# A change to a kernel

A Trainium2 kernel in raw Bass. Each change is traced through the code before it is run; then its result is given, and at the end why.

## The inputs

From the reference program:

~~~python
kernel_name = 'mk_gps_d2_gnn_r8_f89f3c'
~~~

The reference program's inputs, by name, type and shape:

~~~text
x: float32 [1250, 512]
src: int32 [21250]
dst: int32 [21250]
edge_weight: float32 [21250]
L0_gnn_Wp0: float32 [512, 512]
L0_gnn_bp0: float32 [512]
L0_gnn_Wl0: float32 [512, 512]
L0_gnn_bl0: float32 [512]
L0_gnn_Wr0: float32 [512, 512]
L0_gnn_g0: float32 [512]
L0_gnn_be0: float32 [512]
L0_gnn_Wp1: float32 [512, 512]
L0_gnn_bp1: float32 [512]
L0_gnn_Wl1: float32 [512, 512]
L0_gnn_bl1: float32 [512]
L0_gnn_Wr1: float32 [512, 512]
L0_gnn_g1: float32 [512]
L0_gnn_be1: float32 [512]
L0_gnn_Wp2: float32 [512, 512]
L0_gnn_bp2: float32 [512]
L0_gnn_Wl2: float32 [512, 512]
L0_gnn_bl2: float32 [512]
L0_gnn_Wr2: float32 [512, 512]
L0_mix_Wq: float32 [512, 512]
L0_mix_bq: float32 [512]
L0_mix_Wk: float32 [512, 512]
L0_mix_bk: float32 [512]
L0_mix_Wv: float32 [512, 512]
L0_mix_bv: float32 [512]
L0_mix_Wo: float32 [512, 512]
L0_mix_bo: float32 [512]
L0_mix_W1: float32 [512, 256]
L0_mix_b1: float32 [256]
L0_mix_W2: float32 [256, 512]
L0_mix_b2: float32 [512]
L0_mix_g1: float32 [512]
L0_mix_be1: float32 [512]
L0_mix_g2: float32 [512]
L0_mix_be2: float32 [512]
L0_ffn_Wg: float32 [512, 8]
L0_ffn_W1: float32 [8, 512, 256]
L0_ffn_b1: float32 [8, 256]
L0_ffn_W2: float32 [8, 256, 512]
L0_ffn_b2: float32 [8, 512]
L1_gnn_Wm: float32 [512, 256]
L1_gnn_bm: float32 [256]
L1_gnn_W1: float32 [512, 128]
L1_gnn_b1: float32 [128]
L1_gnn_gamma: float32 [128]
L1_gnn_beta: float32 [128]
L1_gnn_W2: float32 [128, 512]
L1_gnn_b2: float32 [512]
L1_mix_W_qkv: float32 [1536, 512]
L1_mix_W_proj: float32 [512, 512]
L1_mix_b_proj: float32 [512]
L1_ffn_Wr_sp: float32 [512, 8]
L1_ffn_br_sp: float32 [8]
L1_ffn_Wr_fq: float32 [512, 8]
L1_ffn_br_fq: float32 [8]
L1_ffn_Ws1: float32 [512, 256]
L1_ffn_bs1: float32 [256]
L1_ffn_Ws2: float32 [256, 512]
L1_ffn_bs2: float32 [512]
L1_ffn_W1_sp: float32 [8, 512, 256]
L1_ffn_b1_sp: float32 [8, 256]
L1_ffn_W2_sp: float32 [8, 256, 512]
L1_ffn_b2_sp: float32 [8, 512]
L1_ffn_W1_fq: float32 [8, 512, 256]
L1_ffn_b1_fq: float32 [8, 256]
L1_ffn_W2_fq: float32 [8, 256, 512]
L1_ffn_b2_fq: float32 [8, 512]
~~~

## The kernel

This version passes the check below. Parts that the changes do not touch are left out, as marked.

~~~python
from contextlib import ExitStack
import numpy as np
import concourse.bass as bass
from concourse import mybir
ALU = mybir.AluOpType
ACT = mybir.ActivationFunctionType
F32 = mybir.dt.float32
F32R = mybir.dt.float32r
BF16 = mybir.dt.bfloat16
I32 = mybir.dt.int32
I16 = mybir.dt.int16
X_AXIS = mybir.AxisListType.X
N = 1250
D = 512
TP = 125
NT = N // TP
KC = D // 128
# ... lines 18 to 73 left out
DENSE = ([("turn", t) for t in range(4)] + [("q", i) for i in range(2)] + [("turn", t) for t in range(4, 8)]
         + [("q", i) for i in range(2, 5)] + [("turn", t) for t in range(8, NT)] + [("q", i) for i in range(5, 12)]
         + all_of("k", NT) + all_of("v", NT) + [("kv", 0), ("ks", 0)])
DJ = {name: j for j, name in enumerate(DENSE)}
DENSE_BANK = [4 + i % 4 if kind == "turn" else i % 4 if kind == "q" else 7 for kind, i in DENSE]
# ... lines 79 to 82 left out
MORE = 1
LEAST = VIS + MORE
# ... lines 85 to 123 left out
def program(nc, A, out):
    ctx = ExitStack()
    with ctx:
# ... lines 127 to 158 left out
        V = sb("V", [128, 4, 512])
        rows = sb("rows", [128, NROW, D])
        home_bc = -(-nc.sbuf_base // 32) * 32
        BC = sb("BC", [128, 2, N + 2])[:, :, 0:N]
# ... lines 163 to 211 left out
        s80 = [sm(80) for _ in range(5)]
# ... lines 213 to 233 left out
        pick = nc.alloc_sbuf_tensor_at("pick", [128, NT, 24], F32R, offset=home_small + 4 * LG0, align_bytes=16)
        heavy_idx = mtop[0:TP, 0:NT].bitcast(I32)
        x_late = [at(AT_Q, (NT - 1) * D)[0:TP, :].rearrange("p (t d) -> p t d", d=D)[:, t, :] for t in range(NT - 1)]
        x_late += [V[0:TP, 3, :]]
        mu = mv[0:TP, :].rearrange("p (t two) -> p t two", two=2)[:, :, 0]
        var = mv[0:TP, :].rearrange("p (t two) -> p t two", two=2)[:, :, 1]
        logits_T = BC[0:8, 0, :]
        heavy_raw = BC[0:16, 0, 0:N // 2].bitcast(I16)
        heavy_top = nc.alloc_sbuf_tensor_at("heavy_top", [128, N], F32R, offset=home_bc, align_bytes=16)
        heavy_c = nc.alloc_sbuf_tensor_at("heavy_c", [128, N], F32R, offset=home_bc + 4 * (N + 2), align_bytes=16)
        tri0 = BC[0:TP, 1, 400:400 + TP]
        lgs2 = V[:, 2, 0:128]
        b2f = V[:, 3, :]
        MfA = A3[0:TP, :].rearrange("p (t d) -> p t d", t=NT)
        MfB = R1[0:TP, 0:NT * 256].rearrange("p (t d) -> p t d", t=NT)
        hg = A3[0:TP, 0:NT * 128].rearrange("p (t d) -> p t d", t=NT)
        flat = rows[:, :, :].rearrange("p s d -> p (s d)")
        xrow = [flat[:, D + D * i:D + D * i + D] for i in range(4)]
        iota128 = rows[0:TP, 2, 0:ST]
        xsT = [V[:, i, :].rearrange("p (k e) -> p k e", k=KC) for i in range(2)]
        hs = [wraw[:, FF * i:FF * i + FF] for i in range(2)]
        hT = [wraw[:, 2 * FF + FF * i:3 * FF + FF * i].rearrange("p (k e) -> p k e", k=2) for i in range(2)]
        ysb = [wraw[:, 4 * FF:4 * FF + D], wraw[:, 4 * FF + D:4 * FF + 2 * D], V[:, 3, :]]
        b1e = V[0:E, 2, :]
        b2e = rows[0:E1 + 1, 0, :]
        _bc = [0]
        def bc(k):
            a = BC[:, 0, _bc[0]:_bc[0] + k]
            _bc[0] += k
            return a
        tri = bc(TP)[0:TP, :]
        k128 = bc(NT)
        t8 = bc(E * E).rearrange("p (e f) -> p e f", e=E)
        i17 = bc(NS)
        pcol = bc(1)
        ntile = bc(E1)
        stile = bc(E1)
        etile = bc(E1)
        cnt16 = bc(E1)
        nk = bc(E1 * NT).rearrange("p (g k) -> p g k", k=NT)
        pp = bc(E1 * E).rearrange("p (g e f) -> p g e f", g=2, e=E)
        cmpE = bc(2 * NS * E).rearrange("p (g i e) -> p g i e", g=2, i=NS)
        exf = bc(2 * NS)
        exi = bc(2 * NS).bitcast(I32)
        ohx = bc(2 * NS)
        slotf = bc(2 * NT)
        sloti = bc(2 * NT).bitcast(I32)
        wk = bc(160)
        backi = bc(2 * NS).bitcast(I32)
        mgate = bc(2 * NS)
        itok = bc(NT)
        assert _bc[0] <= N
        _pk = [AT_R1 + 1384]
        def pk(k):
            a = arena[0:TP, _pk[0]:_pk[0] + k]
            _pk[0] += k
            return a
        oh_place = pk(2 * NT * ST).rearrange("p (g t e) -> p g t e", g=2, t=NT)
        tile_picks = pk(2 * NT * 2 * NS).rearrange("p (g t e) -> p g t e", g=2, t=NT)
        oh_tile = pk(2 * NT * NS).rearrange("p (g t e) -> p g t e", g=2, t=NT)
        tile_f, place_f = pk(2 * NT), pk(2 * NT)
        tile_i = pk(2 * NT).bitcast(I32)
        assert _pk[0] <= AT_R2
        blkQ = small[:, LG0:LG0 + 160].rearrange("p (c m) -> p c m", c=KC)
        blkK = small[:, LG0 + 160:LG0 + 320].rearrange("p (c m) -> p c m", c=KC)
        spread = [V[:, i, 0:KC * WIDE].rearrange("p (c m) -> p c m", c=KC) for i in range(2)]
        head_of = [HL[0:WIDE, 0, 512 * i:512 * i + 512].rearrange("p (c e) -> p c e", c=KC) for i in range(2)]
        shift = mtop[0:40, 16:19]
        esum = mtop[32:40, 0:3]
        etot = mtop[32:40, 3:4]
        slab_home = [at(AT_Q, NT * 500), A1[:, 0:NT * 500], A2[:, 0:NT * 500]]
        def slab_of(i):
            return slab_home[i][0:TP, :].rearrange("p (t e) -> p t e", t=NT)
        wst = [R1[0:TP, NT * 128 * i:NT * 128 * (i + 1)].rearrange("p (t e) -> p t e", t=NT) for i in range(2)]
        wtst = [R1[:, NT * 128 * (2 + i):NT * 128 * (2 + i) + N] for i in range(2)]
        _g = [AT_XX]
        def gr(k, p=128):
            a = arena[0:p, _g[0]:_g[0] + k]
            _g[0] += k
            return a
# ... lines 314 to 323 stand in the diff
        exw = gr(NCH, TP)
        hbf = [gr(NCH // 2, TP).bitcast(BF16) for _ in range(3)]
        assert _g[0] <= AT_ZERO
        dstf = V[0:TP, 1, 176:176 + NCH]
        ew = BC[0:TP, 0, 0:NCH]
        srcf = BC[0:TP, 0, 176:176 + NCH]
        blkf = BC[0:TP, 0, 352:352 + NCH]
        blki = BC[0:TP, 0, 528:528 + NCH].bitcast(I32)
        iota_d = BC[:, 0, 704:704 + BW]
        iota_b = BC[:, 0, 736:736 + NB]
        iota_c = BC[:, 0, 776:780]
        smw = BC[:, 0, 780:784]
        mm2 = BC[:, 0, 784:788]
        bnd_a = BC[:, 0, 800:800 + 2 * NB].rearrange("p (i b) -> p i b", i=2)
        bnd_b = BC[:, 0, 880:880 + 2 * NB].rearrange("p (i b) -> p i b", i=2)
        bnd_v = BC[:, 1, 0:4 * NB].rearrange("p (i b two) -> p i b two", i=2, two=2)
        bnd_c = BC[:, 1, 160:161]
        bnd_f = BC[0:1, 1, 164:164 + 2 * NB].rearrange("p (b two) -> p b two", two=2)
        bnd_i = BC[0:1, 1, 246:246 + 2 * NB].bitcast(I32)
        sm_b = BC[0:TP, 0, 788:789]
        rs = small[0:TP, LG0 + 160:LG0 + 160 + NG * NT].rearrange("p (g t) -> p g t", g=NG)
        rm = small[0:TP, LG0 + 260:LG0 + 260 + NG * NT].rearrange("p (g t) -> p g t", g=NG)
        kvx = BC[:, 0, 0:KC * 130].rearrange("p (c h e) -> p c h e", c=KC, h=2)
        ktot = V[0:TP, 0, :]
        slab_loaded = [sem(f"slab_loaded{i}") for i in range(3)]
        ew_turned = sem("ew_turned")
        ew_top = sem("ew_top")
        ew_spread = sem("ew_spread")
        dst_loaded = sem("dst_loaded")
        src_loaded = sem("src_loaded")
        ew_loaded = sem("ew_loaded")
        ew_max = sem("ew_max")
        cnt_copied = sem("cnt_copied")
        w_reduced = sem("w_reduced")
        xn_stored = sem("xn_stored")
        xn_loaded = sem("xn_loaded")
        wt_stored = [sem(f"wt_stored{i}") for i in range(2)]
        dve_seq = sem("dve_seq")
        pool_seq = sem("pool_seq")
        consts_ready = sem("consts_ready")
        w_loaded = sem("w_loaded")
        w_ready = sem("w_ready")
        w_used = sem("w_used")
        rows_loaded = sem("rows_loaded")
        x_in = [sem(f"x_in{i}") for i in range(2)]
        x_var = sem("x_var")
        x_std = sem("x_std")
        x_scaled = sem("x_scaled")
        x_normed = sem("x_normed")
        x_high = sem("x_high")
        wgl_ready = sem("wgl_ready")
        cols_loaded = sem("cols_loaded")
        exp_done = sem("exp_done")
        dn_full = sem("dn_full")
        dn_free = sem("dn_free")
        e_relu = sem("e_relu")
        e_exp = sem("e_exp")
        staged = sem("staged")
        staged_out = [sem(f"staged_out{i}") for i in range(2)]
        kv_loaded = sem("kv_loaded")
        ktot_added = sem("ktot_added")
        base_summed = sem("base_summed")
        at_full = sem("at_full")
        at_eps = sem("at_eps")
        at_rows = sem("at_rows")
        at_turned = sem("at_turned")
        at_high = sem("at_high")
        at_low = sem("at_low")
        counts_topped = sem("counts_topped")
        out_stored = sem("out_stored")
        oh_ready = sem("oh_ready")
        oh_used = sem("oh_used")
        more_ready = sem("more_ready")
        more_used = sem("more_used")
        bounds_ready = sem("bounds_ready")
        pre_ready = sem("pre_ready")
        blk_full = sem("blk_full")
        turn_full = sem("turn_full")
        turn_free = sem("turn_free")
        wst_stored = [sem(f"wst_stored{i}") for i in range(2)]
        h_low_ready = sem("h_low_ready")
        h_high_ready = sem("h_high_ready")
        heavy_idx_ready = sem("heavy_idx_ready")
        heavy_scattered = sem("heavy_scattered")
        heavy_loaded = sem("heavy_loaded")
        heavy_ready = sem("heavy_ready")
        counts_rounded = sem("counts_rounded")
        row_in = [sem(f"row_in{i}") for i in range(NROW)]
        row_turn = {name: [r for r in STREAM_ROWS if ROW_SLOT[r] == ROW_SLOT[name]].index(name) + 1 for name in STREAM_ROWS}
        var_ready = sem("var_ready")
        std_ready = sem("std_ready")
        shift_scale_ready = sem("shift_scale_ready")
        normed_rows = sem("normed_rows")
        cols_high = sem("cols_high")
        hidden_high = sem("hidden_high")
        hidden_low = sem("hidden_low")
        agg_high = sem("agg_high")
        agg_low = sem("agg_low")
        relu_ready = sem("relu_ready")
        acc_ready = sem("acc_ready")
        acc_stored = [sem(f"acc_stored{g}") for g in range(3)]
        acc_loaded = sem("acc_loaded")
        x_loaded = sem("x_loaded")
        base_loaded = sem("base_loaded")
        b2_loaded = sem("b2_loaded")
        twos_ready = sem("twos_ready")
# ... lines 430 to 1185 left out
        def stream_dve(dve, n, own, settle, row, heads, per_head):
            def stats(src, t):
                own(dve.bn_stats(bnst[0:TP, 6 * t:6 * t + 6], src))
            def spreads(g):
# ... lines 1190 to 1194 left out
                dve.sem_inc(var_ready, 1)
                own(dve.tensor_scalar(u10[0:TP, t0:t1], var[:, t0:t1], LN_EPS, None, ALU.add))
            def scales(site, g):
# ... lines 1198 to 1208 left out
                if site in SHIFTED:
                    own(dve.scalar_tensor_tensor(nbias[0:TP, t0:t1], mu[:, t0:t1], -1.0, r, ALU.mult, ALU.mult))
                    settle()
                    dve.sem_inc(shift_scale_ready, 1)
# ... lines 1213 to 1472 left out
            dve.sem_inc(top_ready, 1)
# ... lines 1474 to 1527 left out
            def shift_out(i):
# ... lines 1529 to 1531 left out
                dve.sem_inc(shift_ready, 1)
# ... lines 1533 to 1553 left out
            dve.sem_inc(heads_spread, 1)
# ... lines 1555 to 1603 left out
            dve.sem_inc(kvb_ready, 1)
# ... lines 1605 to 1749 left out
            dve.sem_inc(onehot_ready, 1)
# ... lines 1751 to 1796 left out
            for g in range(2):
# ... lines 1798 to 1800 left out
                dve.sem_inc(picks_ready, 1)
# ... lines 1802 to 1813 left out
            dve.sem_inc(tile_experts, 1)
            def add_shared(t):
                o = mx_wait(dve, ("sd", t))
                dve.tensor_tensor(R2t[:, t, :], o[0:TP, :], R2t[:, t, :], ALU.add).then_inc(mx_sem(("sd", t)), 1)
                mx_evacuated(dve, ("sd", t))
                dve.sem_inc(base_ready, 1)
            rows_normed(dve, 7, NT)
            for g in range(2):
                add_shared(2 * g)
                add_shared(2 * g + 1)
                o = mx_wait(dve, ("inv", g))
                dve.tensor_scalar(backi[:, NS * g:NS * g + NS], o[:, 0:NS], -1.0, float(N), ALU.mult, ALU.add)\
                    .then_inc(back_ready, 1)
                dve.tensor_copy(mgate[:, NS * g:NS * g + NS], o[:, NS:2 * NS]).then_inc(mx_sem(("inv", g)), 1)
            for t in range(4, NT):
                add_shared(t)
        def load_bounds(eng, regs, g):
            eng.reg_load(regs, bnd_i[0:1, 8 * g:8 * g + 8])
            return [(eng.snap(regs[2 * i], min_val=0, max_val=NCH - LEAST), eng.snap(regs[2 * i + 1], min_val=LEAST, max_val=NCH))
                    for i in range(4)]
        def graph_pe(pe, n, unit, unit_done, v4):
            pe.wait_ge(ew_max, 1)
            pe.transpose(ps[0:1, 6, 0:TP], smw[0:TP, 0:1], ident[0:TP, 0:TP]).then_inc(ew_turned, 1)
            pe.wait_ge(bounds_ready, 1)
            pe.transpose(ps[0:128, 0, 0:TP], dstf[:, 0:128], ident[0:TP, 0:TP])
            pe.transpose(ps[0:NCH - 128, 1, 0:TP], dstf[:, 128:NCH], ident[0:TP, 0:TP]).then_inc(turn_full, 1)
            pe.wait_ge(ew_top, 1)
            pe.matmul(ps[0:TP, 7, 0:2], lhsT=ones2[0:1, 0:1].to_broadcast([1, TP]), rhs=smw[0:1, 2:4], start=True, stop=True,
                      skip_group_check=True).then_inc(ew_spread, 1)
            pe.wait_ge(bounds_ready, 2)
            pe.transpose(ps[0:2 * NB, 2, 0:128], bnd_v[:, 0, :, :].rearrange("p b two -> p (b two)"), ident[:, :])
            pe.transpose(ps[0:2 * NB, 2, 128:NCH],
                         bnd_v[0:NCH - 128, 1, :, :].rearrange("p b two -> p (b two)"),
                         ident[0:NCH - 128, 0:NCH - 128]).then_inc(turn_full, 1)
            pe.wait_ge(bounds_ready, 3)
            pe.transpose(ps[0:1, 3, 0:2 * NB], bnd_c[0:2 * NB, 0:1], ident[0:2 * NB, 0:2 * NB]).then_inc(turn_full, 1)
            def dense_bank(name):
                j = DJ[name]
                b = DENSE_BANK[j]
                if b in DENSE_BANK[:j]:
                    pe.wait_ge(dn_free, j - DENSE_BANK[:j][::-1].index(b))
                return ps[:, b, :]
            def dense_rows(name, t, Hw, Lw):
                o = dense_bank(name)[0:TP, :]
                s = slice(TP * t, TP * t + TP)
                for k in range(KC):
                    pe.matmul(o, lhsT=X0H[:, k, s], rhs=Hw[:, k, :], start=k == 0, stop=False, skip_group_check=True)
                    pe.matmul(o, lhsT=X0H[:, k, s], rhs=Lw[:, k, :], start=False, stop=False, skip_group_check=True)
                    last = pe.matmul(o, lhsT=X0L[:, k, s], rhs=Hw[:, k, :], start=False, stop=k == KC - 1,
                                     skip_group_check=True)
                last.then_inc(dn_full, 1)
            def dense_cols(i, Hw, Lw):
                c0, w = CH[i // KC]
                f = slice(128 * (i % KC), 128 * (i % KC) + 128)
                o = dense_bank(("q", i))[:, 0:w]
                for k in range(KC):
                    pe.matmul(o, lhsT=Hw[:, k, f], rhs=X0H[:, k, c0:c0 + w], start=k == 0, stop=False,
                              skip_group_check=True)
                    pe.matmul(o, lhsT=Lw[:, k, f], rhs=X0H[:, k, c0:c0 + w], start=False, stop=False,
                              skip_group_check=True)
                    last = pe.matmul(o, lhsT=Hw[:, k, f], rhs=X0L[:, k, c0:c0 + w], start=False, stop=k == KC - 1,
                                     skip_group_check=True)
                last.then_inc(dn_full, 1)
            def turn_x(t):
                pe.wait_ge(x_normed, t + 1)
                o = dense_bank(("turn", t))
                for k in range(KC):
                    last = pe.transpose(o[:, TP * k:TP * k + TP], R1t[:, t, 128 * k:128 * k + 128], ident[0:TP, 0:TP])
                last.then_inc(dn_full, 1)
            for t in range(4):
                turn_x(t)
            weights = [v4(w) for w in unit()]
            pe.wait_ge(bounds_ready, 4)
            for name in DENSE[4:NT + 12]:
                if name[0] == "turn":
                    turn_x(name[1])
                else:
                    pe.wait_ge(dn_free, DJ[("turn", GROUPS[name[1] // KC][-1])] + 1)
                    dense_cols(name[1], *weights)
            unit_done()
            pe.wait_ge(pre_ready, 1)
# ... lines 1895 to 1900 stand in the diff
                if b == 6:
                    pe.wait_ge(turn_free, q)
                elif i == 2:
                    pe.wait_ge(turn_free, q - 1)
                for t in range(4 * i, min(4 * i + 4, NT)):
                    last = pe.transpose(ps[:, b, TP * (t - 4 * i):TP * (t - 4 * i) + TP], wst[g % 2][:, t, :],
                                        ident[0:TP, 0:TP])
                last.then_inc(turn_full, 1)
            def kv_part(t):
                pe.wait_ge(kv_loaded, 32 * (t + 1))
                if t == 0:
                    pe.wait_ge(dn_free, DJ[("v", NT - 1)] + 1)
                for c in range(KC):
                    f = slice(128 * c, 128 * c + 128)
                    last = pe.matmul(ps[:, 7, f], lhsT=K0t[:, t, f], rhs=R2t[:, t, f], start=t == 0 and c == 0,
                                     stop=t == NT - 1, skip_group_check=True)
                if t == NT - 1:
                    last.then_inc(dn_full, 1)
            def key_sums():
                pe.wait_ge(dn_free, DJ[("kv", 0)] + 1)
                pe.wait_ge(ktot_added, NT)
                for c in range(KC):
                    last = pe.matmul(ps[:, 7, 2 * c:2 * c + 2], lhsT=ktot[:, 128 * c:128 * c + 128], rhs=ones2[0:TP, :],
                                     start=True, stop=True, skip_group_check=True)
                last.then_inc(dn_full, 1)
            for b in range(NB):
                if b % 4 == 0:
                    bounds = load_bounds(pe, regs, b // 4)
                lo, hi = bounds[b % 4]
                if b < 2:
                    pe.wait_ge(dn_free, DJ[("q", (10, 11)[b])] + 1)
                else:
                    pe.wait_ge(w_reduced, b - 1)
                def visit(buffer, c, start):
                    for t in range(NT):
                        last = pe.matmul(ps[:, 3 * (b % 2) + t // 4, 128 * (t % 4):128 * (t % 4) + 128],
                                         lhsT=buffer[:, 128 * t:128 * t + 128], rhs=pre_flat[:, bass.ds(c * 128, 128)],
                                         start=(start and t % 4 == 0), stop=False, skip_group_check=True)
                    return last
                for i in range(VIS):
                    pe.wait_ge(oh_ready, VIS * b + i + 1)
                    visit(oh[i], lo + i, i == 0).then_inc(oh_used, 1)
# ... lines 1943 to 1950 stand in the diff
                    if kind == "kv":
                        kv_part(t)
                    elif kind == "ks":
                        key_sums()
                    else:
                        if t == 0:
                            weights = [v4(w) for w in unit()]
                        dense_rows((kind, t), t, *weights)
                        if t == NT - 1:
                            unit_done()
                if b >= 5 and b % 4:
                    turn_part((b - 5) // 4, (b - 5) % 4, 6)
            def attend(t):
                b = (6, 0)[t % 2]
                if t == 0:
                    pe.wait_ge(dn_free, len(DENSE))
                    pe.wait_ge(turn_free, 3 * (NG - 1))
                elif t == 1:
                    pe.wait_ge(w_reduced, NB - 1)
                else:
                    pe.wait_ge(at_rows, t - 1)
                for c in range(KC):
                    last = pe.matmul(ps[0:TP, b + c // 2, 130 * (c % 2):130 * (c % 2) + 130],
                                     lhsT=q_part(c)[:, TP * t:TP * t + TP], rhs=kvx[:, c, :, :].rearrange("p h e -> p (h e)"),
                                     start=True, stop=True, skip_group_check=True)
                last.then_inc(at_full, 1)
            def turn_rows(t):
                pe.wait_ge(at_rows, t + 1)
                if t >= 2:
                    pe.wait_ge(at_low, t - 1)
                elif t == 1:
                    pe.wait_ge(w_reduced, NB)
                for k in range(KC):
                    last = pe.transpose(ps[:, 2 + t % 2, TP * k:TP * k + TP], K0t[:, t, 128 * k:128 * k + 128],
                                        ident[0:TP, 0:TP])
                last.then_inc(at_turned, 1)
            attend(0)
            attend(1)
            for t in range(NT):
                turn_rows(t)
                if t + 2 < NT:
                    attend(t + 2)
            for i in range(3):
                turn_part(NG - 1, i, LAST_TURN[i])
        def graph_dve(dve, n, own, settle, row):
            def bounds_to_registers():
                dve.wait_ge(turn_full, 3)
                at_row = ps[0:1, 3, 0:2 * NB].rearrange("p (b two) -> p b two", two=2)
                dve.tensor_scalar(bnd_f[:, :, 0], at_row[:, :, 0], -1.0, float(NCH), ALU.mult, ALU.add).then_inc(dve_seq, 1)
                n.seq += 1
                dve.wait_ge(dve_seq, n.seq)
                dve.tensor_scalar(bnd_f[:, :, 0], bnd_f[:, :, 0], float(NCH - LEAST), None, ALU.min).then_inc(dve_seq, 1)
                n.seq += 1
                dve.wait_ge(dve_seq, n.seq)
                dve.tensor_scalar(bnd_f[:, :, 1], bnd_f[:, :, 0], float(LEAST), None, ALU.add).then_inc(dve_seq, 1)
                n.seq += 1
                dve.wait_ge(dve_seq, n.seq)
                dve.tensor_tensor(bnd_f[:, :, 1], bnd_f[:, :, 1], at_row[:, :, 1], ALU.max).then_inc(dve_seq, 1)
                n.seq += 1
                dve.wait_ge(dve_seq, n.seq)
                dve.tensor_copy(bnd_i, bnd_f.rearrange("p b two -> p (b two)")).then_inc(bounds_ready, 1)
            def q_out(i):
                c0, w = CH[i // KC]
                dve.wait_ge(e_exp, i + 1)
                dve.scalar_tensor_tensor(q_part(i % KC)[:, c0:c0 + w], ps[:, DENSE_BANK[DJ[("q", i)]], 0:w],
                                         bq_more[:, i % KC:i % KC + 1], V[:, i % 4, 0:w], ALU.add, ALU.max)\
                    .then_inc(dn_free, 1)
            def dense_row(kind, t):
                j = t if kind == "k" else NT + t
                dve.wait_ge(dn_full, DJ[(kind, t)] + 1)
                row_ready(dve, "b" + kind)
                if j >= 2:
                    dve.wait_ge(staged_out[j % 2], 16 * (j // 2))
                else:
                    dve.wait_ge(e_exp, 12)
                    dve.wait_ge(dn_free, DJ[("q", 11)] + 1)
                dve.tensor_tensor(V[0:TP, 2 * (j % 2), :], ps[0:TP, 7, :], row("b" + kind), ALU.add).then_inc(dn_free, 1)
                if kind == "v":
                    dve.wait_ge(dn_free, DJ[(kind, t)] + 1)
                    dve.sem_inc(staged, 1)
            def key_out(t):
                dve.wait_ge(e_exp, 12 + t + 1)
                v = V[0:TP, 2 * (t % 2), :]
                dve.scalar_tensor_tensor(v, v, 1.0, V[0:TP, 2 * (t % 2) + 1, :], ALU.add, ALU.max).then_inc(staged, 1)
            def kv_out():
                dve.wait_ge(dn_full, DJ[("kv", 0)] + 1)
                dve.tensor_tensor(kvx[:, :, :, 0:64], ps[:, 7, :].rearrange("p (c h e) -> p c h e", c=KC, h=2),
                                  mask_p[:, :].rearrange("p (h e) -> p h e", h=2).unsqueeze(1).to_broadcast([128, KC, 2, 64]),
                                  ALU.mult).then_inc(dn_free, 1)
            def key_sums_out():
                dve.wait_ge(dn_full, DJ[("ks", 0)] + 1)
                dve.tensor_tensor(kvx[:, :, :, 64:65].rearrange("p c h o -> p c (h o)"),
                                  ps[:, 7, 0:2 * KC].rearrange("p (c two) -> p c two", two=2),
                                  mask_p[:, :].rearrange("p (h e) -> p h e", h=2)[:, :, 0].unsqueeze(1)
                                  .to_broadcast([128, KC, 2]), ALU.mult).then_inc(dn_free, 1)
            sraw, draw = V[0:TP, 0, 0:NCH].bitcast(I32), V[0:TP, 1, 0:NCH].bitcast(I32)
            sizes = (128, NCH - 128)
            dve.wait_ge(ew_loaded, 16)
            dve.tensor_reduce(smw[0:TP, 0:1], ew, X_AXIS, ALU.max).then_inc(ew_max, 1)
            dve.wait_ge(dst_loaded, 16)
            dve.tensor_copy(dstf, draw).then_inc(bounds_ready, 1)
            own(dve.tensor_scalar(blki, draw, 5, None, ALU.logical_shift_right))
            dve.wait_ge(src_loaded, 16)
            own(dve.tensor_copy(srcf, sraw))
# ... lines 2055 to 2061 stand in the diff
            settle()
            dve.wait_ge(consts_ready, CONSTS)
            dve.wait_ge(ew_turned, 1)
            own(dve.tensor_reduce(smw[0:1, 1:2], ps[0:1, 6, 0:TP], X_AXIS, ALU.max))
            settle()
            dve.tensor_scalar(smw[0:1, 2:4], smw[0:1, 1:2].to_broadcast([1, 2]), 0.0, -1.0, ALU.max, ALU.mult)\
                .then_inc(ew_top, 1)
            dve.wait_ge(turn_full, 1)
            for h, k in enumerate(sizes):
                own(dve.tensor_reduce(mm2[0:k, 2 * h:2 * h + 1], ps[0:k, h, 0:TP], X_AXIS, ALU.min))
                own(dve.tensor_reduce(mm2[0:k, 2 * h + 1:2 * h + 2], ps[0:k, h, 0:TP], X_AXIS, ALU.max))
            settle()
            for h, k in enumerate(sizes):
                own(dve.tensor_scalar(bnd_a[0:k, h, :], iota_b[0:k, :], mm2[0:k, 2 * h + 1:2 * h + 2], None, ALU.is_le))
                own(dve.tensor_scalar(bnd_b[0:k, h, :], iota_b[0:k, :], float(BW - 1), mm2[0:k, 2 * h:2 * h + 1],
                                      ALU.add, ALU.is_ge))
            settle()
            for h, k in enumerate(sizes):
                own(dve.tensor_tensor(bnd_a[0:k, h, :], bnd_a[0:k, h, :], bnd_b[0:k, h, :], ALU.mult))
            settle()
            for h, k in enumerate(sizes):
                for w in range(2):
                    own(dve.tensor_scalar(bnd_v[0:k, h, :, w], bnd_a[0:k, h, :], iota_c[0:k, 2 * h + w:2 * h + w + 1], None,
                                          ALU.mult))
            settle()
            dve.sem_inc(bounds_ready, 1)
            own(dve.tensor_tensor(pre[:, 0:NCH, 0, :], iota_d[0:TP, :].unsqueeze(1).to_broadcast([TP, NCH, BW]),
                                  dlow.unsqueeze(2).to_broadcast([TP, NCH, BW]), ALU.is_equal))
            dve.wait_ge(turn_full, 2)
            dve.tensor_reduce(bnd_c[0:2 * NB, 0:1], ps[0:2 * NB, 2, 0:NCH], X_AXIS, ALU.max).then_inc(bounds_ready, 1)
            for t in range(NT):
                if t % 5 == 0:
                    dve.wait_ge(x_in[t // 5], 16)
                own(dve.bn_stats(bnst[0:TP, 6 * t:6 * t + 6], R1t[:, t, :]))
            settle()
            for t in range(NT):
                own(dve.bn_aggr(mv[0:TP, 2 * t:2 * t + 2], bnst[0:TP, 6 * t:6 * t + 6]))
            settle()
            dve.sem_inc(x_var, 1)
            own(dve.tensor_scalar(u10[0:TP, :], var, LN_EPS, None, ALU.add))
            bounds_to_registers()
            dve.wait_ge(x_std, 1)
            own(dve.reciprocal(rstd[0:TP, :], std[0:TP, :]))
            settle()
            own(dve.tensor_tensor(t10[0:TP, :], rstd[0:TP, :], rstd[0:TP, :], ALU.mult))
            settle()
            own(dve.scalar_tensor_tensor(t10[0:TP, :], u10[0:TP, :], -0.5, t10[0:TP, :], ALU.mult, ALU.mult))
            settle()
            own(dve.scalar_tensor_tensor(rstd[0:TP, :], t10[0:TP, :], 1.5, rstd[0:TP, :], ALU.add, ALU.mult))
            settle()
            own(dve.scalar_tensor_tensor(nbias[0:TP, :], mu, -1.0, rstd[0:TP, :], ALU.mult, ALU.mult))
            settle()
            dve.sem_inc(x_scaled, 1)
            def turn_low(t):
                s = slice(TP * t, TP * t + TP)
                dve.wait_ge(x_high, t + 1)
                dve.tensor_tensor(X0L[:, :, s], ps[:, DENSE_BANK[DJ[("turn", t)]], 0:TP * KC]
                                  .rearrange("p (k e) -> p k e", k=KC), X0H[:, :, s].bitcast(F32), ALU.subtract)\
                    .then_inc(dn_free, 1)
            def weighted_part(i):
                own(dve.tensor_copy(hbf[i], exw))
                settle()
                if i < 2:
                    own(dve.tensor_tensor(exw, exw, hbf[i], ALU.subtract))
                own(dve.tensor_tensor(pre[:, 0:NCH, 1 + i, :], pre[:, 0:NCH, 0, :],
                                      hbf[i].unsqueeze(2).to_broadcast([TP, NCH, BW]), ALU.mult))
                settle()
            dve.wait_ge(exp_done, 2)
            weighted_part(0)
            dve.wait_ge(cols_loaded, 32)
            own(dve.tensor_scalar(bq_less, cols[:, COLS["bq"]:COLS["bq"] + 4], -1.0, None, ALU.mult))
            own(dve.tensor_scalar(bq_more, cols[:, COLS["bq"]:COLS["bq"] + 4], 1.0, None, ALU.add))
            settle()
            dve.wait_ge(exp_done, 3)
            dve.tensor_tensor(wgL[:, :, :], wg[:, :].rearrange("p (k e) -> p k e", k=KC), wgH[:, :, :].bitcast(F32),
                              ALU.subtract).then_inc(wgl_ready, 1)
            for j, (kind, i) in enumerate(DENSE[0:NT + 12]):
                if kind == "turn":
                    turn_low(i)
                else:
                    q_out(i)
                if (kind, i) in (("turn", 3), ("turn", 7)):
                    weighted_part(1 + (i == 7))
                    if i == 7:
                        dve.sem_inc(pre_ready, 1)
            dve.wait_ge(bounds_ready, 4)
# ... lines 2148 to 2153 stand in the diff
                if b == 0:
                    dve.wait_ge(xn_stored, 16)
                if b % 4 == 0 and g >= 2:
                    dve.wait_ge(wst_stored[g % 2], 16 * (g // 2))
                    dve.wait_ge(turn_full, 3 + 3 * (g - 1))
                o = ps[0:TP, 3 * (b % 2):3 * (b % 2) + 3, :].rearrange("p m e -> p (m e)")[:, 0:128 * NT]
                dve.tensor_reduce(wst[g % 2][:, :, BW * (b % 4):BW * (b % 4) + BW],
                                  o.rearrange("p (t a e) -> p t e a", a=4, e=BW)[:, :, :, 1:4], X_AXIS, ALU.add)\
                    .then_inc(w_reduced, 1)
                if b % 4 == 3:
                    dve.wait_ge(w_reduced, b + 1)
                    own(dve.tensor_reduce(rs[:, g, :], wst[g % 2], X_AXIS, ALU.add))
                    own(dve.tensor_reduce(rm[:, g, :], CT[:, :, 128 * g:128 * g + 128], X_AXIS, ALU.max))
            for b in range(NB):
                if b % 4 == 0:
                    bounds = load_bounds(dve, regs, b // 4)
                lo, hi = bounds[b % 4]
                def one_hot(buffer, c):
                    return dve.tensor_scalar(buffer, iota_s[0:TP, :], srcx[:, bass.ds(c, 1)], -float(BLK * b),
                                             ALU.subtract, ALU.is_equal)
                for i in range(VIS):
                    if b >= 1:
                        dve.wait_ge(oh_used, VIS * (b - 1) + i + 1)
                    one_hot(oh[i], lo + i).then_inc(oh_ready, 1)
# ... lines 2178 to 2185 stand in the diff
                        dense_row(kind, t)
                    elif kind == "ks":
                        key_sums_out()
                    elif t == NT - 1:
                        kv_out()
                if b - 2 in IN_LOOP and IN_LOOP[b - 2][0] == "k":
                    key_out(IN_LOOP[b - 2][1])
                if b >= 1:
                    read_block(b - 1)
            read_block(NB - 1)
            def attended(t):
                dve.wait_ge(at_eps, t + 1)
                own(dve.reciprocal(s80[1][0:TP, 8 * t:8 * t + 8], s80[0][0:TP, 8 * t:8 * t + 8]))
                settle()
                b = (6, 0)[t % 2]
                o = ps[0:TP, b:b + 2, 0:260].rearrange("p m (h e) -> p m h e", e=65)
                dve.tensor_tensor(K0t[:, t, :].rearrange("p (m h e) -> p m h e", m=2, h=4), o[:, :, :, 0:64],
                                  s80[1][0:TP, 8 * t:8 * t + 8].rearrange("p (m h) -> p m h", m=2).unsqueeze(3)
                                  .to_broadcast([TP, 2, 4, 64]), ALU.mult).then_inc(at_rows, 1)
            def attended_low(t):
                s = slice(TP * t, TP * t + TP)
                dve.wait_ge(at_high, t + 1)
                dve.tensor_tensor(XL[:, :, s], ps[:, 2 + t % 2, 0:TP * KC].rearrange("p (k e) -> p k e", k=KC),
                                  XH[:, :, s].bitcast(F32), ALU.subtract).then_inc(at_low, 1)
            for t in range(NT):
                attended(t)
                if t >= 1:
                    attended_low(t - 1)
            attended_low(NT - 1)
            settle()
            own(dve.tensor_reduce(rsum[0:TP, :], rs.rearrange("p g t -> p t g"), X_AXIS, ALU.add))
            own(dve.tensor_reduce(wtop[0:TP, 0:NT], rm.rearrange("p g t -> p t g"), X_AXIS, ALU.max))
            settle()
            own(dve.tensor_scalar(wtop[0:TP, NT:2 * NT], wtop[0:TP, 0:NT], 4096.0, None, ALU.is_gt))
            own(dve.tensor_scalar(t10[0:TP, :], rsum[0:TP, :], EPS, None, ALU.add))
            own(dve.tensor_scalar(valid[0:TP, :], rsum[0:TP, :], 0.0, None, ALU.is_gt))
            settle()
            dve.sem_inc(counts_topped, 1)
            own(dve.reciprocal(rinv[0:TP, :], t10[0:TP, :]))
            settle()
        def graph_act(act, n):
            act.dma_start(ew, A["ew"]).then_inc(ew_loaded, 16)
            act.dma_start(R1t[:, 5:NT, :], A["x"][:, 5:NT, :]).then_inc(x_in[1], 16)
            act.dma_start(cols[:, :], A["cols"]).then_inc(cols_loaded, 16)
            act.dma_start(wg[:, :], A["wg"]).then_inc(cols_loaded, 16)
            act.wait_ge(consts_ready, CONSTS)
            act.wait_ge(ew_spread, 1)
            act.activation(sm_b, ps[0:TP, 7, 0:1], ACT.Copy).then_inc(exp_done, 1)
            act.wait_ge(exp_done, 1)
            act.activation(exw, ew, ACT.Exp, bias=sm_b).then_inc(exp_done, 1)
            act.wait_ge(cols_loaded, 32)
            act.activation(wgH[:, :, :], wg[:, :].rearrange("p (k e) -> p k e", k=KC), ACT.Copy).then_inc(exp_done, 1)
            act.wait_ge(x_var, 1)
            act.activation(std[0:TP, :], var, ACT.Sqrt, bias=lneps[0:TP, :]).then_inc(x_std, 1)
            act.wait_ge(x_scaled, 1)
            def norm_x(t):
                act.activation(R1t[:, t, :], R1t[:, t, :], ACT.Identity, bias=nbias[0:TP, t:t + 1],
                               scale=rstd[0:TP, t:t + 1]).then_inc(x_normed, 1)
            def turn_high(t):
                j = DJ[("turn", t)]
                act.wait_ge(dn_full, j + 1)
                act.activation(X0H[:, :, TP * t:TP * t + TP],
                               ps[:, DENSE_BANK[j], 0:TP * KC].rearrange("p (k e) -> p k e", k=KC), ACT.Copy)\
                    .then_inc(x_high, 1)
            def query_exp(i):
                c0, w = CH[i // KC]
                v = V[:, i % 4, 0:w]
                act.wait_ge(dn_full, DJ[("q", i)] + 1)
                if i >= 4:
                    act.wait_ge(dn_free, DJ[("q", i - 4)] + 1)
                act.activation(v, ps[:, DENSE_BANK[DJ[("q", i)]], 0:w], ACT.Relu, scale=-1.0, bias=bq_less[:, i % KC:i % KC + 1])\
                    .then_inc(e_relu, 1)
                act.wait_ge(e_relu, i + 1)
                act.activation(v, v, ACT.Exp, scale=-1.0).then_inc(e_exp, 1)
            for t in range(4):
                norm_x(t)
            for t in range(4):
                turn_high(t)
            for t in range(4, NT):
                norm_x(t)
# ... lines 2266 to 2274 left out
            for kind, i in DENSE[4:NT + 12]:
                if kind == "turn":
# ... lines 2277 to 2341 left out
        def _(sp):
# ... lines 2343 to 2402 left out
        def _(pool):
# ... lines 2404 to 2436 left out
            for u in range(len(UNITS)):
# ... lines 2438 to 2460 left out
                if u == 4:
                    pool.wait_ge(zeroed, 16)
                    pool.wait_ge(heavy_idx_ready, 1)
                    for t in range(NT):
                        pool.indirect_dma_start(
                            out=d_heavy, out_offset=bass.IndirectOffsetOnAxis(ap=heavy_idx[:, t:t + 1], axis=0),
# ... lines 2467 to 2489 left out
            def fetch_rows(q):
# ... lines 2491 to 2494 left out
                pool.indirect_dma_start(
                    out=xrow[q % 4], out_offset=None, in_=d_xg,
                    in_offset=bass.IndirectOffsetOnAxis(ap=backi[:, q:q + 1], axis=0), bounds_check=N - 1, oob_is_err=False)\
# ... lines 2498 to 2502 left out
            for q in range(2 * NS):
# ... lines 2504 to 2509 left out
                pool.indirect_dma_start(
                    out=out, out_offset=bass.IndirectOffsetOnAxis(ap=backi[:, q:q + 1], axis=0),
# ... lines 2512 to 2516 left out
        def _(pe):
# ... lines 2518 to 2542 left out
            def hidden(q, e):
# ... lines 2544 to 2550 left out
                for k in range(KC):
                    pe.matmul(o, lhsT=xsT[q % 2][:, k, :], rhs=wbank[g][:, bass.ds(e + FF * k, FF)],
# ... lines 2553 to 2568 left out
            def expert_out(q, e):
# ... lines 2570 to 2574 left out
                for k in range(2):
                    last = pe.matmul(ps[:, 6 + q % 2, :], lhsT=hT[q % 2][:, k, :],
                                     rhs=wbank[q // NS][:, bass.ds(e + 1024 + D * k, D)], start=k == 0, stop=k == 1,
# ... lines 2578 to 2580 left out
            def expert_of(q):
                return pe.value_load(exi[0:1, q:q + 1], min_val=0, max_val=(E - 1) * UNIT)
# ... lines 2583 to 2599 left out
        def _(act):
# ... lines 2601 to 2623 left out
        def _(dve):
# ... lines 2625 to 2704 left out
~~~

## The check

Each version is built for the chip and then run in the instruction-level simulator with its race detector on. The run must end, and the outputs must be finite and agree with the reference within bounds. A version can fail by a data race, a semaphore race, a deadlock, NaN or inf, wrong values, a read of memory that it has not written, or a refusal by the build. The simulator fills memory that was never written with NaN and refuses most reads of bytes that still belong to an earlier tile.

## Change 1, to the kernel above

~~~diff
--- before.py
+++ after.py
@@ -314,10 +314,10 @@
         bq_less, bq_more = gate[:, 0:4], gate[:, 4:8]
         pre_flat = gr(NCP * 64, TP).bitcast(BF16)
         pre = pre_flat.rearrange("p (c a e) -> p c a e", a=4, e=BW)
-        oh = [gr(NT * 64, TP).bitcast(BF16), gr(NT * 64, TP).bitcast(BF16),
+        oh = [gr(NT * 64, TP).bitcast(BF16), BC[0:TP, 0, 0:NT * 64].bitcast(BF16),
               rows[0:TP, 3:5, :].rearrange("p s d -> p (s d)")[:, 0:NT * 64].bitcast(BF16),
               BC[0:TP, 1, 526:526 + NT * 64].bitcast(BF16)]
-        more = [gr(NT * 64, TP).bitcast(BF16) for _ in range(MORE)]
+        more = gr(2 * NT * 64, TP).bitcast(BF16).rearrange("p (i e) -> p i e", i=2)
         iota_s = gr(NT * 64).bitcast(I16)
         srcx = gr(NCP, TP)
         dlow = gr(NCH, TP)
@@ -1895,6 +1895,8 @@
             mores = pe.alloc_register("pe_mores")
             regs = [pe.alloc_register(f"pe_bound{i}") for i in range(8)]
             pe.reg_mov(mores, 0)
+            turn = pe.alloc_register("pe_turn")
+            pe.reg_mov(turn, 0)
             def turn_part(g, i, b):
                 q = 3 * g + i
                 pe.wait_ge(w_reduced, 4 * g + 4)
@@ -1943,8 +1945,10 @@
                 with pe.Fori(lo + VIS, hi, MORE) as c:
                     for i in range(MORE):
                         pe.wait_ge(more_ready, pe.snap(mores) + 1)
-                        visit(more[i], c + i, False).then_inc(more_used, 1)
+                        side = pe.snap(turn, min_val=0, max_val=1)
+                        visit(more[:, bass.ds(side, 1), :].rearrange("p o e -> p (o e)"), c + i, False).then_inc(more_used, 1)
                         pe.reg_add(mores, mores, 1)
+                        pe.reg_alu(turn, turn, 1, ALU.bitwise_xor)
                 pe.drain().then_inc(blk_full, 1)
                 if b in IN_LOOP:
                     kind, t = IN_LOOP[b]
@@ -2055,7 +2059,7 @@
             settle()
             own(dve.tensor_copy(blkf, blki))
             settle()
-            dve.sem_inc(more_used, MORE)
+            dve.sem_inc(more_used, 2)
             dve.wait_ge(bounds_ready, 1)
             own(dve.scalar_tensor_tensor(srcx[:, 0:NCH], blkf, float(BLK), srcf, ALU.mult, ALU.add))
             own(dve.scalar_tensor_tensor(dlow, blkf, -float(BW), dstf, ALU.mult, ALU.add))
@@ -2148,6 +2152,8 @@
             mores = dve.alloc_register("dve_mores")
             regs = [dve.alloc_register(f"dve_bound{i}") for i in range(8)]
             dve.reg_mov(mores, 0)
+            turn = dve.alloc_register("dve_turn")
+            dve.reg_mov(turn, 0)
             def read_block(b):
                 g = b // 4
                 dve.wait_ge(cnt_copied, b + 1)
@@ -2178,8 +2184,10 @@
                 with dve.Fori(lo + VIS, hi, MORE) as c:
                     for i in range(MORE):
                         dve.wait_ge(more_used, dve.snap(mores) + 1)
-                        one_hot(more[i], c + i).then_inc(more_ready, 1)
+                        side = dve.snap(turn, min_val=0, max_val=1)
+                        one_hot(more[:, bass.ds(side, 1), :].rearrange("p o e -> p (o e)"), c + i).then_inc(more_ready, 1)
                         dve.reg_add(mores, mores, 1)
+                        dve.reg_alu(turn, turn, 1, ALU.bitwise_xor)
                 if b - 1 in IN_LOOP:
                     kind, t = IN_LOOP[b - 1]
                     if kind in ("k", "v"):
~~~

### Trace

1. The hunks in order.
- Buffers: `oh[1]` moves from the `gr` area to `BC[0:TP, 0, 0:NT * 64]`, which is partitions 0-124, slot 0, fp32 columns 0-639. `more` becomes one pair of `NT*64` halves, viewed as `[TP, 2, 1280]` bf16.
- PE registers: a new `turn` starts at 0.
- PE loop: `more[i]` becomes `more[:, bass.ds(side, 1), :]`, and `turn` is xored with 1 after each trip.
- DVE start: `more_used` is seeded with 2 in place of `MORE` = 1.
- DVE registers: a `turn` of its own.
- DVE loop: the same indexed half and xor.

2. Space in the `gr` area. Before, two `oh` buffers and one `more` took 3 * 640 = 1920 words. After, one `oh` and `gr(2 * NT * 64)` also take 640 + 1280 = 1920. `iota_s`, `srcx`, `dlow` and the rest keep their offsets, and `assert _g[0] <= AT_ZERO` is unaffected.

3. Does the two-slot credit hold for `more`? DVE trip 0 waits `more_used >= 1` and trip 1 waits `>= 2`; both are met by the seed. Trip 2 waits `>= 3`, which needs the PE's increment for trip 0, the last reader of half 0. Trip 3 needs `>= 4`, the use of half 1. In the middle, trip 20 waits 21, so 19 PE uses, the last being trip 18 on the same half. The PE waits `more_ready >= n + 1` before trip n. Both engines run `Fori(lo + VIS, hi, MORE)` on the same bounds, so the two `turn` values stay equal. The increment is on the last matmul of the visit, and the Trainium skill on TensorE states that matmuls complete in program order. This handshake closes.

4. Operand legality. `side` has bounds 0 to 1, so the slice stays within the pair. After the rearrange, `visit` still slices `[:, 128*t : 128*t+128]` of 1280 bf16 elements. Register offsets are already used on `pre_flat` and `srcx`; here they appear also on `lhsT` and on the one-hot output. The Trainium skill does not say anything against this form, nor about `reg_alu`'s arguments; nothing printed shows a refusal.

5. Who else owns columns 0-639 of BC slot 0 early? `ew` is 0:NCH, `srcf` starts at 176, `blkf` at 352, `blki` at 528; `iota_d` starts at 704, beyond the new buffer. `ew` is read by DVE's max and by ACT's `Exp` with `then_inc(exp_done, 1)`; DVE passes `exp_done >= 2` and `>= 3` well before block 0. `srcf`, `blkf` and `blki` are read only by DVE's set-up, with `settle()` calls following. The first `one_hot(oh[1], ...)` therefore lands on dead bytes. The input vectors give no conflict.

6. Another name over the same bytes: `kvx = BC[:, 0, 0:KC * 130]`. With KC = 4 this is columns 0-519 on all 128 partitions, wholly inside `oh[1]`'s columns for partitions 0-124. Is `kvx` written only after the last block? `kv_out()` and `key_sums_out()` are called inside `for b in range(NB)`, under `if b - 1 in IN_LOOP`. `attend(0)` waits `dn_free >= len(DENSE)`, which counts `("kv", 0)` and `("ks", 0)`, so both must run in that loop. `IN_LOOP` itself is left out, but the order is fixed: `key_sums()` waits `dn_free >= DJ[("kv", 0)] + 1`, so the kv result is copied before the ks matmuls are issued. Hence at least one later block follows the one whose DVE turn runs `kv_out()`.

7. Is `oh[1]` live there? `oh` has four entries and is walked by `for i in range(VIS)`; the line defining VIS is left out. A four-entry list indexed by VIS, with `oh[2]` and `oh[3]` given homes, indicates VIS = 4, so `oh[1]` is written and read in every block.

8. Take the DVE block B that runs `kv_out()`. DVE first writes `oh[0..3]` and increments `oh_ready` to VIS*(B+1), then runs the extra trips. `kv_out()` then waits `dn_full >= DJ[("kv", 0)] + 1`, which the PE supplies during its block B-1, through `kv_part(NT - 1)`. That precedes the PE's visits of block B, so it says nothing about the PE's reads of `oh[1]` in block B. The DVE multiply writes `kvx[:, :, :, 0:64]` with no wait on `oh_used` for block B.

9. Could the `more_used` waits supply that order? `hi` is at least `lo + LEAST` and LEAST = VIS + 1, so a block has at least one extra trip. With a credit of 2, the first and second trip of block B wait only for uses from earlier blocks; only a third trip would wait on a use in block B, after `oh[1]` was read. With one or two trips nothing orders the PE's `lhsT=buffer[...]` read of `oh[1]` before the DVE write. The trip count depends on data not printed. `key_sums_out()`, one or more blocks later, writes `kvx[:, :, :, 64:65]` in the same way.

10. What happens even if timing is lucky? In the next block DVE waits `oh_used >= VIS*B + 2` and runs `one_hot(oh[1], ...)` over columns 0-639, destroying the `kvx` products on 125 partitions. `kv_out`'s increment goes to `dn_free`, and no DVE wait on it stands between that write and the next block's one-hot in the printed lines either; the Trainium skill treats program order of two VectorE operations as no fence for visibility. `attend(t)` then multiplies queries by `kvx` holding one-hot bit patterns. Wrong attention rows follow on every schedule.

11. Weighing. The credit, parity and space of the `more` pair are sound. The fault is `oh[1]` laid over `kvx` while both are live. Corrupted values are certain, but the unordered DVE write against the PE read in block B is met during the block loop, before any output exists, and the race detector is on. The forecast is a data race, with wrong values behind it if the trip counts happened to order those accesses.

Verdict before the run: it fails with a data race (chance of passing: 4 in 100).

### Result

The version failed with a data race.

~~~text
RaceCondition: Single-core race (core 0)
WRITE(BC) without proper synchronization with prior op READ(BC) which is PE instruction #2430, but this WRITE is only synchronized with PE instructions through #2415.
Prior Instruction I-8057 :  PE Matmult out=[dt.float32@ps_set+1536:[[4096, 128], [1, 128]]] in=[dt.bfloat16@arena_set:R[PE_tmp_8055][[96624, 125], [1, 128]], dt.bfloat16@BC_set:[[5008, 125], [1, 128]]] start_tensor_calc=False stop_tensor_calc=False tile_size=(128, 128) tile_position=(0, 0) 
Current Instruction I-21794 : DVE TensorTensor wait:S[dn_full]>=43 out=[dt.float32@BC_set:[[2504, 128], [65, 8], [1, 64]]] in=[dt.float32@ps_set+3584:[[4096, 128], [1, 512]], dt.float32@mask_p_set:[[128, 128], [0, 4], [1, 128]]] op=AluOpType.mult  update:S[dn_free]++1
~~~

## Trying a fix

Step 8 found it: I-8057 reads `oh[1]` tile 0 at BC offset 0, and I-21794 is `kv_out()`, `dn_full>=43` from `DJ[("kv", 0)] + 1`, writing `kvx`. Since step 10 makes both contents live, disjoint columns are needed, not a wait; `kvx` ends at 520.

~~~diff
--- before.py
+++ after.py
@@ -315,5 +315,5 @@
         pre_flat = gr(NCP * 64, TP).bitcast(BF16)
         pre = pre_flat.rearrange("p (c a e) -> p c a e", a=4, e=BW)
-        oh = [gr(NT * 64, TP).bitcast(BF16), BC[0:TP, 0, 0:NT * 64].bitcast(BF16),
+        oh = [gr(NT * 64, TP).bitcast(BF16), BC[0:TP, 0, 520:520 + NT * 64].bitcast(BF16),
               rows[0:TP, 3:5, :].rearrange("p s d -> p (s d)")[:, 0:NT * 64].bitcast(BF16),
               BC[0:TP, 1, 526:526 + NT * 64].bitcast(BF16)]
~~~

Columns 520-1159 of slot 0 miss `kvx` (0-519) and fit in 1250. They cover the end of `blkf`, `blki`, the iotas, `smw`, `mm2`, `sm_b`, `bnd_a` and `bnd_b`; all printed readers finish in set-up, ordered before block 0 by `settle()` and `exp_done`. `bnd_i` is in slot 1. The new risk is a left-out user of columns 640-1159, or an early writer of a later BC view; `oh[3]` likely already forces such writers to wait. Chance of passing: 85 in 100.

The patched version passed the check.

The pass shows that `oh[1]` met no conflict on columns 520-1159 of slot 0 in this simulator run; whether the left-out lines use those columns cannot be read from the printed code, and the patched version was not run on a chip. The forecast's `oh[3]` argument about left-out writers was a guess, and the pass shows only that no conflict arose in this run. The patch cures the fault: the overlap goes, no wait is added, and the indexed `more` pair with its credit of 2 stays whole.

## Why change 1 failed

The Trainium skill's architecture overview gives the rule: engines run in parallel and synchronize only through semaphores. In the failing run no wait before `kv_out()` covered this block's reads of `oh[1]`; only a third extra trip in that block would have supplied one, and the trip count depends on the data. Before the change `oh[1]` lay in the `gr` area, apart from `kvx`, so the same write needed no such wait. A chip would be harmed too: PE may read product bits as one-hots, and the next block's one-hot overwrites `kvx` whatever the timing.

The trace in hindsight. Step 8 decided it, with the overlap from step 6. Step 7 rested on an inference, since the line defining VIS is left out; the PE read in the message shows that `oh[1]` is in use. Step 6 rightly needed no `IN_LOOP` entries. Step 9 left the trip count open, and the message shows that no third-trip wait ordered this read.

The second fault, step 10's overwrite of `kvx` by the next one-hot, was not reached by the failing run. The patched version does not have it, since the two buffers no longer share columns; a wait on `oh_used` before `kv_out()` alone would have left it in place. The pass supports steps 3 and 4 in the simulator, for the `more` pair and its register offsets.

To carry over. When a buffer moves onto bytes that other names also cover, list every such name, and for each write through one name find what orders it after the last read of the bytes through the other. Where both contents are still needed, no wait is enough, and the bytes must be disjoint.
